# A change to a kernel

A Trainium2 kernel in raw Bass. Each change is traced through the code before it is run; then its result is given, and at the end why.

## The inputs

The reference program's inputs, by name, type and shape:

~~~text
x: float32 [128, 64, 128]
ctx_1024: float32 [128, 64, 128]
mask_BxSxS2_bf0: bool [128, 64, 64]
L0_attn_Wq: float32 [128, 128]
L0_attn_bq: float32 [128]
L0_attn_Wk: float32 [128, 128]
L0_attn_bk: float32 [128]
L0_attn_Wv: float32 [128, 128]
L0_attn_bv: float32 [128]
L0_attn_Wo: float32 [128, 128]
L0_attn_bo: float32 [128]
L0_xattn_Wq: float32 [128, 128]
L0_xattn_Wk: float32 [128, 128]
L0_xattn_Wv: float32 [128, 128]
L0_xattn_Wo: float32 [128, 128]
L0_ffn_W1: float32 [8, 512, 128]
L0_ffn_W2: float32 [8, 128, 512]
L0_ffn_Wr: float32 [8, 128]
~~~

## The kernel

This version passes the check below. Parts that the changes do not touch are left out, as marked.

~~~python
import numpy as np
import concourse.bass as bass
from concourse import mybir
from contextlib import ExitStack
F32, F16, BF16, U8, U32, I32 = (mybir.dt.float32, mybir.dt.float16, mybir.dt.bfloat16, mybir.dt.uint8, mybir.dt.uint32, mybir.dt.int32)
ACT = mybir.ActivationFunctionType
ALU = mybir.AluOpType
AX = mybir.AxisListType
B, S, D = 128, 64, 128
TOK = B * S
P = 128
NT = TOK // P
GT = 4
GTOK = GT * P
G = NT // GT
GB = GTOK // S
HB = GB // 2
E, DFF, FC = 8, 512, 4
EPS = 1e-5
WS = 64.0
IWS = 1.0 / WS
BIG = float(2.0 ** 100)
RT = 256
NTILE = 72
ROWS = NTILE * RT
KS = TOK // RT
NX = 24 + P + NTILE + KS
class Layer:
    def __init__(self, name, heads, cross, w):
        self.name, self.cross = name, cross
        self.dk = D // heads
        self.quads = heads // 4
        self.nh = self.quads * 2
        self.wq, self.wk, self.wv, self.wo = w
        self.qclasses = 4 if cross else 2
        self.class_slots = {1: (0, 1, 2, 3), 3: (4, 5), 4: (6, 7)} if cross else {0: (0, 1), 1: (4, 5, 6, 7)}
        self.masks = 8 if cross else 0
        self.qscale = IWS * float(np.float32(self.dk ** -0.5))
    def classes(self, quad):
        return 2 * (quad // 2), 2 * (quad % 2)
SELF = Layer("self", 8, False, (0, 1, 2, 3))
CROSS = Layer("cross", 16, True, (4, 5, 6, 7))
def wait(eng, sem, value):
    if isinstance(value, int) and value <= 0:
        return
    eng.wait_ge(sem, value)
def wait_apart(eng, sem, value, reached, count):
    value = value if isinstance(value, int) else eng.to_reg(value)
    eng.wait_ge(reached, count)
    wait(eng, sem, value)
def first_group(g):
    return isinstance(g, int) and g == 0
def units(layer):
    return [(u // 2, u % 2) for u in range(layer.nh)]
def program(nc, x, ctx_in, mask, wstack, biases, w1, w2, wr, const, out):
    ctx = ExitStack()
    with ctx:
        def sb(name, shape, dt):
            return ctx.enter_context(nc.sbuf_tensor(name, shape, dt))
        def sem(name):
            return ctx.enter_context(nc.semaphore(name))
        X = sb("X", [P, NT, D], F32)
        ident = sb("ident", [P, P], F32)
        cst = sb("cst", [P, NX], F32)
        Wf = sb("Wf", [P, 8, D], F32)
        Wh = sb("Wh", [P, 8, D], F16)
# ... lines 67 to 76 left out
        negI = sb("negI", [P, P], BF16)
        W1h = sb("W1h", [P, E * DFF], F16)
        W1l = sb("W1l", [P, E * DFF], F16)
        W2h = sb("W2h", [P, E * DFF], F16)
        W2l = sb("W2l", [P, E * DFF], F16)
        wst = sb("wst", [P, E * DFF], F32)
        xth = [sb(f"xth{i}", [P, GTOK], F16) for i in range(2)]
        xtl = [sb(f"xtl{i}", [P, GTOK], F16) for i in range(2)]
# ... lines 85 to 114 left out
        mhalf = sb("mhalf", [P, GT], F32)
        rstd = sb("rstd", [P, GT], F32)
        XTa = sb("XTa", [P, 2 * TOK], F16)
        xhl = XTa[:].rearrange("p (t c) -> p t c", c=2 * D)
        tri = sb("tri", [P, P], F16)
        M16 = sb("M16", [P, E * NT], F16)
        pos = [sb(f"pos{k}", [P, NT], U32) for k in range(2)]
        tabw = sb("tabw", [P, NTILE], I32)
        blank = sb("blank", [P, 2 * D], F16)
        xd = nc.dram_tensor("xd", (ROWS, 2 * D), F16).ap()
        yd = nc.dram_tensor("yd", (ROWS, D), F32).ap()
        lg, prob, hot0, hot1 = (wst[:, n * NT * E:(n + 1) * NT * E].rearrange("p (t e) -> p t e", e=E) for n in range(4))
        hot = (hot0, hot1)
        rt = wst[:, 4 * NT * E:4 * NT * E + 7 * NT].rearrange("p (r t) -> p r t", t=NT)
        yg = [[wst[:, o:o + GTOK].rearrange("p (t d) -> p t d", t=GT) for o in pair] for pair in ((0, 512), (2560, 3072))]
        kzh, kzl = ([XTa[:, n * 4 * GTOK:(n + 1) * 4 * GTOK].rearrange("p (b c s) -> p b c s", b=GB, c=4) for n in (m, m + 1)]
                    for m in (0, 2))
        s32 = pr + [xs[i][:].rearrange("p t d -> p (t d)") for i in range(2)]
        sh = pth + xth
        sl = ptl + xtl
        xt = [q[:].rearrange("p (c r) -> p c r", c=2) for q in cth + ctl]
        yb = [at[n // 2][:, 2 * (n % 2):2 * (n % 2) + 2, :] for n in range(4)]
        bank = [ctx.enter_context(nc.psum_tensor(f"bank{i}", [P, 512], F32)) for i in range(8)]
        SC, TB, PVB, M0, M1 = bank[0:2], bank[2:4], bank[4:6], bank[6], bank[7]
# ... lines 139 to 145 left out
        NAMES = ("xs xt xh xl ct ch cl q qh ql k kh klo kl kz v vh vl s mx inj ex t ph pl pv rc nm at ah al o zz st mv rs fin").split()
        sems = {la.name: {n: sem(f"{la.name}_{n}") for n in NAMES} for la in (SELF, CROSS)}
        r_xt, r_xh, r_xl, r_lg, r_hr, r_lr = (sem(n) for n in "r_xt r_xh r_xl r_lg r_hr r_lr".split())
        r_sub, r_ex, r_mk, r_m, r_rank, r_pos, r_tab, cleared = (sem(n) for n in "r_sub r_ex r_mk r_m r_rank r_pos r_tab cleared".split())
        sent = [sem(f"sent{n}") for n in range(4)]
        f_h, f_si, f_sl, f_y, f_ev, f_z, f_ac, f_st, f_mv, f_rs, f_fin, stored = (sem(n) for n in (
            "f_h f_si f_sl f_y f_ev f_z f_ac f_st f_mv f_rs f_fin stored").split())
        ld_t = [sem(f"ld_t{n}") for n in range(4)]
        st_y = [sem(f"st_y{n}") for n in range(4)]
        ld_y = [sem(f"ld_y{n}") for n in range(2)]
        block = ctx.enter_context(nc.Block())
        x_v = x.rearrange("b s d -> (b s) d").rearrange("(g t p) d -> g p t d", t=GT, p=P)
        c_v = ctx_in.rearrange("b s d -> (b s) d").rearrange("(g t p) d -> g p t d", t=GT, p=P)
        o_v = out.rearrange("b s d -> (b s) d").rearrange("(g t p) d -> g p t d", t=GT, p=P)
        m_v = mask.rearrange("(g b) q k -> g q b k", b=GB)
        def over_groups(eng, body):
            body(0, 0, G - 1)
            body(1, 1, G - 2)
            with eng.Fori(1, G // 2 - 1) as j:
                body(2 * j, 0, 2)
                body(2 * j + 1, 1, 2)
            for g in range(G - 2, G):
                body(g, g % 2, G - 1 - g)
        def vsrc(la, b2_, jp):
            return M0[S * b2_:S * b2_ + S, :].rearrange("p (n j c d) -> p n j c d", j=2, c=2, d=la.dk)[:, :, jp]
        def vdst(la, part, i, b2_, jp):
            return vz[la.name, part][i][S * jp:S * jp + S, b2_, :, jp, :, 0:la.dk]
        @block.sync
        def _(sp):
            sp.dma_start(ident[:], const[:, 0:P]).then_inc(ld_w, 16)
            sp.dma_start(cst[:], const[:, P:P + NX]).then_inc(ld_w, 16)
            sp.dma_start(Wf[:], wstack.rearrange("w p d -> p w d")).then_inc(ld_w, 16)
            sp.dma_start(Wrf[:], wr).then_inc(ld_w, 16)
            sp.dma_start(bf[0:1, :], biases).then_inc(ld_w, 16)
            sp.dma_start(bf[1:2, :], biases).then_inc(ld_w, 16)
            for g in range(2):
                sp.dma_start(X[:, g * GT:(g + 1) * GT, :], x_v[g]).then_inc(ld_x[g], 16)
            with sp.Fori(1, G // 2) as j:
                for i in range(2):
                    wait_apart(sp, ld_x[i], 16 * j, ld_x[i], 16)
                    sp.dma_start(X[:, bass.ds((2 * j + i) * GT, GT), :], x_v[bass.ds(2 * j + i, 1)].rearrange("o p t d -> p (o t) d")).then_inc(ld_x[i], 16)
            sp.dma_start(wst[:], w1).then_inc(ld_w1, 16)
            sp.wait_ge(pool_ready, POOL_READY)
            sp.dma_start(xd.rearrange("(p r) c -> p r c", p=P), blank[:].unsqueeze(1).to_broadcast([P, ROWS // P, 2 * D])).then_inc(cleared, 16)
            for g in range(2):
                sp.dma_start(cin[g][:], c_v[g]).then_inc(ld_c[g], 16)
                for c in range(2):
                    sp.dma_start(mraw[g][S * c:S * c + S], m_v[g]).then_inc(ld_m[g], 16)
            sp.wait_ge(w1_split, 2)
            sp.dma_start(wst[:], w2).then_inc(ld_w2, 16)
            sc = sems["cross"]
            with sp.Fori(1, G // 2) as j:
                for i in range(2):
                    wait_apart(sp, sc["ct"], 2 * j + i - 1, ld_x[i], 16)
                    sp.dma_start(cin[i][:], c_v[bass.ds(2 * j + i, 1)].rearrange("o p t d -> p (o t) d")).then_inc(ld_c[i], 16)
                    wait_apart(sp, mask_done, 2 * j + i - 1, ld_x[i], 16)
                    for c in range(2):
                        sp.dma_start(mraw[i][S * c:S * c + S], m_v[bass.ds(2 * j + i, 1)].rearrange("o q b k -> q (o b) k")).then_inc(ld_m[i], 16)
            def load(i):
                sp.dma_start_transpose(xt[i % 4], xd[i * RT:(i + 1) * RT, :]).then_inc(ld_t[i % 4], 16)
            def store(i):
                sp.wait_ge(f_ev, i + 1)
                sp.dma_start(yd[i * RT:(i + 1) * RT, :].rearrange("(r p) d -> p r d", p=P), yb[i % 4]).then_inc(st_y[i % 4], 16)
            for q in sent:
                sp.wait_ge(q, 16 * 32)
            for i in range(4):
                load(i)
            for i in range(NTILE):
                if i + 4 < NTILE:
                    sp.wait_ge(f_h, 2 * i + 2)
                    load(i + 4)
                store(i)
            for g in range(G):
                sp.wait_ge(f_fin, g + 1)
                sp.dma_start(o_v[g], z[:]).then_inc(stored, 16)
            sp.wait_ge(stored, 16 * G)
        @block.gpsimd
        def _(pool):
            nc.gpsimd.memset(ones2[:], 1.0).then_inc(pool_ready, 1)
            nc.gpsimd.memset(mhalf[:], -0.5).then_inc(pool_ready, 1)
            nc.gpsimd.memset(b2[:], 0.0).then_inc(pool_ready, 1)
            nc.gpsimd.memset(blank[:], 0.0).then_inc(pool_ready, 1)
            zeroed = [nc.gpsimd.memset(v[:].rearrange("p a b c d e -> p (a b c d e)"), 0.0).then_inc(pool_ready, 1)
                      for pair in vz.values() for v in pair]
            pool.wait_ge(pool_ready, 4 + len(zeroed))
            for la in (SELF, CROSS):
                for v in vz[la.name, "h"]:
                    for jp in range(2):
                        for par in range(2):
                            nc.gpsimd.memset(v[S * jp:S * jp + S, par, :, jp, :, la.dk:la.dk + 1], WS).then_inc(pool_ready, 1)
            def stage(g, i, done, transposed):
                if not isinstance(g, int) or g >= 2:
                    wait_apart(pool, transposed, g - 1, pool_ready, POOL_READY)
                nc.gpsimd.tensor_copy(xs[i][:], X[:, bass.ds(g * GT, GT), :]).then_inc(done, 1)
            def inv_std(g, stats_done, before, done):
                wait_apart(pool, stats_done, g + 1, pool_ready, POOL_READY)
                nc.gpsimd.tensor_scalar(ve[:], mv[:, :, 1], EPS, None, ALU.add).then_inc(var_eps, 1)
                pool.wait_ge(var_eps, before + g + 1)
                nc.gpsimd.tensor_tensor(rstd[:], ve[:], mhalf[:], ALU.pow).then_inc(done, 1)
            def convert(g, i):
                wait_apart(pool, ld_m[i], 16 * (g - i) + 32, pool_ready, POOL_READY)
                if not isinstance(g, int) or g >= 2:
                    wait_apart(pool, sems["cross"]["s"], (g - 1) * CROSS.nh, pool_ready, POOL_READY)
                nc.gpsimd.tensor_copy(mbf[i][:], mraw[i][:]).then_inc(mask_done, 1)
            def attention(la, before):
                s = sems[la.name]
                def ahead(g, i):
                    if not la.cross:
                        wait_apart(pool, ld_x[i], 8 * (g - i) + 16, pool_ready, POOL_READY)
                    stage(g, i, s["xs"], s["xt"])
                    if la.cross:
                        convert(g, i)
                def body(g, i, follow):
                    if follow >= 2:
                        ahead(g + 2, i)
                    if not first_group(g):
                        inv_std(g - 1, s["mv"], before, s["rs"])
                ahead(0, 0)
                ahead(1, 1)
                over_groups(pool, body)
                inv_std(G - 1, s["mv"], before, s["rs"])
            pool.wait_ge(pool_ready, POOL_READY)
            attention(SELF, 0)
            pool.wait_ge(sems["self"]["fin"], G)
            attention(CROSS, G)
            pool.wait_ge(sems["cross"]["fin"], G)
            wipe = xs[0][:].rearrange("p t d -> p (t d)")
            nc.gpsimd.memset(wipe, 1.0).then_inc(r_mk, 1)
            pool.wait_ge(r_mk, 1)
            nc.gpsimd.memset(wipe.rearrange("p (e t) -> p e t", t=NT)[:, :, 0:1], 0.0).then_inc(r_mk, 1)
            for g in range(G):
                ts = slice(g * GT, (g + 1) * GT)
                pool.wait_ge(r_hr, g + 1)
                nc.gpsimd.tensor_tensor(xhl[:, ts, D:2 * D], X[:, ts, :], xhl[:, ts, 0:D], ALU.subtract).then_inc(r_lr, 1)
            pool.wait_ge(r_lr, G)
            pool.wait_ge(r_pos, 2)
            pool.wait_ge(cleared, 16)
            for t in range(NT):
                if t % 16 == 0 and t >= 32:
                    pool.wait_ge(sent[t // 16 - 2], 16 * 32)
                for k in range(2):
                    nc.gpsimd.indirect_dma_start(out=xd, out_offset=bass.IndirectOffsetOnAxis(ap=pos[k][:, t:t + 1], axis=0),
                                                 in_=xhl[:, t, :], in_offset=None).then_inc(sent[t // 16], 16)
            def gather(g):
                if g >= 2:
                    pool.wait_ge(f_z, 2 * (g - 2) + 2)
                for t in range(GT):
                    for k in range(2):
                        n = g * GT + t
                        nc.gpsimd.indirect_dma_start(out=yg[g % 2][k][:, t, :], out_offset=None, in_=yd,
                                                     in_offset=bass.IndirectOffsetOnAxis(ap=pos[k][:, n:n + 1], axis=0)).then_inc(ld_y[g % 2], 16)
            for n in range(4):
                pool.wait_ge(st_y[n], 16 * (NTILE // 4))
            gather(0)
            gather(1)
            for g in range(G):
                if g + 2 < G:
                    gather(g + 2)
                inv_std(g, f_mv, 2 * G, f_rs)
        @block.tensor
        def _(pe):
            def three(out_, l, r, start=True, stop=True, last_inc=None, **kw):
                (lh, ll), (rh, rl) = l, r
                nc.tensor.matmul(out_, lh, rh, start=start, stop=False, **kw)
                nc.tensor.matmul(out_, lh, rl, start=False, stop=False, **kw)
                return nc.tensor.matmul(out_, ll, rh, start=False, stop=stop, **kw)
            def attention(la):
                s = sems[la.name]
                us = units(la)
                W = 4 * (la.dk + 1)
                def XT(g, i):
                    pe.wait_ge(s["xs"], g + 1)
                    wait(pe, s["vl"], g)
                    for t in range(GT):
                        m = nc.tensor.transpose(M0[:, t * P:(t + 1) * P], xs[i][:, t, :], ident[:])
                    m.then_inc(s["xt"], 1)
                def CT(g, i):
                    pe.wait_ge(ld_c[i], 8 * (g - i) + 16)
                    wait(pe, s["klo"], g)
                    wait(pe, s["zz"], g - 2)
                    for t in range(GT):
                        m = nc.tensor.transpose(M1[:, t * P:(t + 1) * P], cin[i][:, t, :], ident[:])
                    m.then_inc(s["ct"], 1)
                def proj(out_, w, r, bias, done):
                    m = three(out_, (Wh[:, w, :], Wl[:, w, :]), r, stop=bias is None)
                    if bias is not None:
                        m = nc.tensor.matmul(out_, b2[:, bias * D:(bias + 1) * D], ones2[:], start=False, stop=True)
                    m.then_inc(done, 1)
                def Qp(g, i):
                    pe.wait_ge(s["xl"], g + 1)
                    proj(M0[:], la.wq, (xth[i][:], xtl[i][:]), None if la.cross else 0, s["q"])
                def Kp(g, i):
                    if la.cross:
                        pe.wait_ge(s["cl"], g + 1)
                        proj(M1[:], la.wk, (cth[i][:], ctl[i][:]), None, s["k"])
                    else:
                        wait(pe, s["zz"], g - 2)
                        proj(M1[:], la.wk, (xth[i][:], xtl[i][:]), 1, s["k"])
                def Vp(g, i):
                    pe.wait_ge(s["ql"], g + 1)
                    src = (cth[i], ctl[i]) if la.cross else (xth[i], xtl[i])
                    for t in range(GT):
                        c = slice(t * P, (t + 1) * P)
                        m = three(M0[:, c], (src[0][:, c], src[1][:, c]), (Wh[:, la.wv, :], Wl[:, la.wv, :]), stop=la.cross)
                        if not la.cross:
                            m = nc.tensor.matmul(M0[:, c], ones2[:, 0:P], b2[:, 2 * D:3 * D], start=False, stop=True)
                    m.then_inc(s["v"], 1)
                def scores(g, u, i):
# ... lines 354 to 361 left out
                    if la.cross:
                        if u == 0:
                            pe.wait_ge(mask_done, g + 1)
                        nc.tensor.matmul(bnk[:].rearrange("p (b j k) -> p b j k", b=HB, j=2), bigI[:],
                                         mbf[i][:, half * HB:(half + 1) * HB, :].unsqueeze(2).to_broadcast([P, HB, 2, S]),
                                         start=True, stop=False, skip_group_check=True)
                    for b in range(HB):
                        bb = half * HB + b
                        l = [q[i][:, bb, qc:qc + 2, :].rearrange("p c s -> p (c s)") for q in (qzh, qzl)]
                        r = [k[i][:, bb, kc:kc + 2, :].rearrange("p c s -> p (c s)") for k in (kzh, kzl)]
                        m = three(bnk[:, b * P:(b + 1) * P], l, r, start=b == 0 and not la.cross, stop=False, skip_group_check=True)
                    m.then_inc(s["s"], 1)
                def less_max(g, u):
                    pe.wait_ge(s["mx"], g * la.nh + u + 1)
                    nc.tensor.matmul(SC[u % 2][:].rearrange("p (r k) -> p r k", k=S), negI[:],
                                     mx[u % 2][:].unsqueeze(2).to_broadcast([P, 8, S]),
                                     start=False, stop=True, skip_group_check=True).then_inc(s["inj"], 1)
                def flip(g, u, i):
                    n = g * la.nh + u
                    pe.wait_ge(s["ex"], n + 1)
                    wait(pe, s["pl"], n - 1)
                    for b in range(HB):
                        m = nc.tensor.transpose(TB[u % 2][:, b * P:(b + 1) * P], pr[u % 2][:, b * P:(b + 1) * P], ident[:])
                    m.then_inc(s["t"], 1)
                def values(g, u, i):
                    n = g * la.nh + u
                    quad, half = us[u]
                    pe.wait_ge(s["pl"], n + 1)
                    wait(pe, s["nm"], n - 1)
                    if u == 0:
                        pe.wait_ge(s["vl"], g + 1)
                    for b in range(HB):
                        bb = half * HB + b
                        c = slice(b * P, (b + 1) * P)
                        v = [vz[la.name, part][i][:, bb % 2, (bb // 2) * la.quads + quad].rearrange("p j c d -> p (j c d)") for part in "hl"]
                        m = three(PVB[u % 2][:, b * W:(b + 1) * W], (pth[u % 2][:, c], ptl[u % 2][:, c]), v)
                    m.then_inc(s["pv"], 1)
                def AT(g, i):
                    pe.wait_ge(s["nm"], (g + 1) * la.nh)
                    pe.wait_ge(s["klo"], min(g + 3, G) if isinstance(g, int) else g + 3)
                    for t in range(GT):
                        m = nc.tensor.transpose(M1[:, t * P:(t + 1) * P], at[i][:, t, :], ident[:])
                    m.then_inc(s["at"], 1)
                def O(g, i):
                    pe.wait_ge(s["al"], g + 1)
                    for t in range(GT):
                        c = slice(t * P, (t + 1) * P)
                        m = three(M1[:, c], (ath[:, c], atl[:, c]), (Wh[:, la.wo, :], Wl[:, la.wo, :]), stop=la.cross)
                        if not la.cross:
                            m = nc.tensor.matmul(M1[:, c], ones2[:, 0:P], b2[:, 3 * D:4 * D], start=False, stop=True)
                    m.then_inc(s["o"], 1)
# ... lines 413 to 465 left out
            def rows_ahead(g, i):
                if g >= 2:
                    pe.wait_ge(r_xl, g - 1)
                for t in range(GT):
                    m = nc.tensor.transpose(bank[i][:, t * P:(t + 1) * P], X[:, g * GT + t, :], ident[:])
                m.then_inc(r_xt, 1)
            def logits(g, i):
                pe.wait_ge(r_xl, g + 1)
                for t in range(GT):
                    n = g * GT + t
                    rows = [q[i][:, t * P:(t + 1) * P] for q in (xth, xtl)]
                    m = three(bank[2][:, n * E:(n + 1) * E], rows, (Wrh[:], Wrl[:]))
                m.then_inc(r_lg, 1)
# ... lines 479 to 486 left out
            H, Y = bank[0:6], bank[6:8]
            base = {}
            def cols(i, f):
                return bass.ds(base[i] + f * P, P)
            def up(i, c):
                n = 2 * i + c
                if c == 0:
                    base[i] = pe.value_load(tabw[0:1, i:i + 1], min_val=0, max_val=(E - 1) * DFF)
                    pe.wait_ge(ld_t[i % 4], 16 * (i // 4 + 1))
                if n >= 6:
                    pe.wait_ge(f_si, n - 5)
                for h in range(2):
                    w = cols(i, 2 * c + h)
                    m = three(H[n % 6][:, h * RT:(h + 1) * RT], (W1h[:, w], W1l[:, w]), (xt[i % 4][:, 0, :], xt[i % 4][:, 1, :]),
                              start=h == 0, skip_group_check=True)
                m.then_inc(f_h, 1)
            def down(i, c):
# ... lines 504 to 513 left out
                if c == 1:
                    m.then_inc(f_y, 1)
            pe.wait_ge(r_tab, 1)
            pe.wait_ge(w1_split, 2)
            pe.wait_ge(w2_split, 2)
# ... lines 519 to 526 left out
        def _(act):
            act.wait_ge(ld_w, 96)
            nc.scalar.activation(Wh[:], Wf[:], ACT.Copy, scale=WS).then_inc(wh_done, 1)
            def attention(la):
                s = sems[la.name]
                us = units(la)
                def xh(g, i):
                    act.wait_ge(s["xt"], g + 1)
                    nc.scalar.activation(xth[i][:], M0[:], ACT.Copy).then_inc(s["xh"], 1)
                def ch(g, i):
                    act.wait_ge(s["ct"], g + 1)
                    nc.scalar.activation(cth[i][:], M1[:], ACT.Copy).then_inc(s["ch"], 1)
                def qkh(g, i):
                    act.wait_ge(s["q"], g + 1)
                    nc.scalar.activation(qh[:], M0[:], ACT.Copy, scale=la.qscale).then_inc(s["qh"], 1)
                    act.wait_ge(s["k"], g + 1)
                    nc.scalar.activation(kh[:], M1[:], ACT.Copy, scale=IWS).then_inc(s["kh"], 1)
                def classes(g, i, part):
                    act.wait_ge(s["qh"], g + 1)
                    act.wait_ge(s["kh"], g + 1)
                    for c in part:
                        src, dst, c = (qh, qzh[i], c) if c < 4 else (kh, kzh[i], c - 4)
                        k = la.masks + c + (0 if src is qh else 4)
                        m = nc.scalar.activation(dst[:, :, c, :], src[:].rearrange("p (b s) -> p b s", b=GB), ACT.Copy,
                                                 scale=cst[:, k:k + 1])
                    if part[-1] == 7:
                        m.then_inc(s["kz"], 1)
                def vh(g, i):
                    act.wait_ge(s["v"], g + 1)
                    for b2_ in range(2):
                        for jp in range(2):
                            m = nc.scalar.activation(vdst(la, "h", i, b2_, jp), vsrc(la, b2_, jp), ACT.Copy)
                    m.then_inc(s["vh"], 1)
                def ex(g, u):
                    act.wait_ge(s["inj"], g * la.nh + u + 1)
                    nc.scalar.activation(pr[u % 2][:], SC[u % 2][:], ACT.Exp).then_inc(s["ex"], 1)
                def ph(g, u):
                    act.wait_ge(s["t"], g * la.nh + u + 1)
                    nc.scalar.activation(pth[u % 2][:], TB[u % 2][:], ACT.Copy).then_inc(s["ph"], 1)
                def ah(g):
                    act.wait_ge(s["at"], g + 1)
                    nc.scalar.activation(ath[:], M1[:], ACT.Copy).then_inc(s["ah"], 1)
# ... lines 569 to 623 left out
        def _(dve):
            links = [0]
            def link(ins):
                links[0] += 1
                ins.then_inc(prep, 1)
                dve.wait_ge(prep, links[0])
# ... lines 630 to 643 left out
            def split_w(dst_h, dst_l, ready, done):
                dve.wait_ge(ready, 16)
                nc.vector.tensor_scalar(dst_h[:], wst[:], WS, None, ALU.mult).then_inc(done, 1)
                dve.wait_ge(done, 1)
                nc.vector.scalar_tensor_tensor(out=dst_l[:], in0=wst[:], scalar=WS, in1=dst_h[:], op0=ALU.mult, op1=ALU.subtract).then_inc(done, 1)
            def attention(la):
                s = sems[la.name]
                us = units(la)
                W = 4 * (la.dk + 1)
                def low(dst, psum, high, scale, done):
                    nc.vector.scalar_tensor_tensor(out=dst, in0=psum, scalar=scale, in1=high, op0=ALU.mult, op1=ALU.subtract).then_inc(done, 1)
                def xl(g, i):
                    dve.wait_ge(s["xh"], g + 1)
                    nc.vector.tensor_tensor(xtl[i][:], M0[:], xth[i][:], ALU.subtract).then_inc(s["xl"], 1)
                def cl(g, i):
                    dve.wait_ge(s["ch"], g + 1)
                    nc.vector.tensor_tensor(ctl[i][:], M1[:], cth[i][:], ALU.subtract).then_inc(s["cl"], 1)
                def qkl(g, i):
                    dve.wait_ge(s["qh"], g + 1)
                    low(ql[:], M0[:], qh[:], la.qscale, s["ql"])
                    dve.wait_ge(s["kh"], g + 1)
                    low(kl[:], M1[:], kh[:], IWS, s["klo"])
                def classes(g, i, part):
                    dve.wait_ge(s["ql"], g + 1)
                    dve.wait_ge(s["klo"], g + 1)
                    for c in part:
                        src, dst, c = (ql, qzl[i], c) if c < 4 else (kl, kzl[i], c - 4)
                        k = la.masks + c + (0 if src is ql else 4)
                        m = nc.vector.tensor_scalar(dst[:, :, c, :], src[:].rearrange("p (b s) -> p b s", b=GB),
                                                    cst[:, k:k + 1], None, ALU.mult)
                    if part[-1] == 7:
                        m.then_inc(s["kl"], 1)
                def vl(g, i):
                    dve.wait_ge(s["vh"], g + 1)
                    for b2_ in range(2):
                        for jp in range(2):
                            m = nc.vector.tensor_tensor(vdst(la, "l", i, b2_, jp), vsrc(la, b2_, jp), vdst(la, "h", i, b2_, jp), ALU.subtract)
                    m.then_inc(s["vl"], 1)
                def top(g, u):
                    n = g * la.nh + u
                    dve.wait_ge(s["s"], n + 1)
                    nc.vector.tensor_reduce(mx[u % 2][:], SC[u % 2][:].rearrange("p (r k) -> p r k", k=S), AX.X, ALU.max).then_inc(s["mx"], 1)
                def pl(g, u):
                    dve.wait_ge(s["ph"], g * la.nh + u + 1)
                    nc.vector.tensor_tensor(ptl[u % 2][:], TB[u % 2][:], pth[u % 2][:], ALU.subtract).then_inc(s["pl"], 1)
# ... lines 689 to 704 left out
                def al(g):
                    dve.wait_ge(s["ah"], g + 1)
                    nc.vector.tensor_tensor(atl[:], M1[:], ath[:], ALU.subtract).then_inc(s["al"], 1)
                def xg(g):
                    return X[:, bass.ds(g * GT, GT), :]
                def stats(g):
                    dve.wait_ge(s["o"], g + 1)
                    nc.vector.scalar_tensor_tensor(out=z[:], in0=M1[:].rearrange("p (t d) -> p t d", t=GT), scalar=IWS, in1=xg(g),
                                                   op0=ALU.mult, op1=ALU.add).then_inc(s["zz"], 1)
                    dve.wait_ge(s["zz"], g + 1)
                    layer_stats(s["st"], s["mv"], g)
                def finish(g):
                    layer_norm(s["rs"], g, xg(g), s["fin"])
                def body(g, i, follow):
# ... lines 719 to 750 left out
                qkl(0, 0)
                for part in la.class_slots.values():
                    classes(0, 0, part)
                vl(0, 0)
# ... lines 755 to 762 left out
                stats(G - 1)
                finish(G - 1)
            def layer_stats(st_sem, mv_sem, g):
                for t in range(GT):
                    m = nc.vector.bn_stats(st[:, t, :], z[:, t, :])
                m.then_inc(st_sem, 1)
                wait_apart(dve, st_sem, g + 1, prep, PREP)
                for t in range(GT):
                    m = nc.vector.bn_aggr(mv[:, t, :], st[:, t, :])
                m.then_inc(mv_sem, 1)
            def layer_norm(rs_sem, g, dst, done):
                dve.wait_ge(rs_sem, g + 1)
                for t in range(GT):
                    m = nc.vector.tensor_scalar(dst[:, t, :], z[:, t, :], mv[:, t, 0:1], rstd[:, t:t + 1], ALU.subtract, ALU.mult)
                m.then_inc(done, 1)
            attention(SELF)
# ... lines 779 to 786 left out
            dve.wait_ge(r_lg, G)
            link(nc.vector.tensor_scalar(lg, bank[2][:].rearrange("p (t e) -> p t e", e=E), IWS, None, ALU.mult))
            def each(v):
                return v.unsqueeze(2).to_broadcast([P, NT, E])
            link(nc.vector.tensor_reduce(rt[:, 0], lg, AX.X, ALU.max))
            nc.vector.tensor_tensor(lg, lg, each(rt[:, 0]), ALU.subtract).then_inc(r_sub, 1)
            dve.wait_ge(r_ex, 1)
            link(nc.vector.tensor_reduce(rt[:, 1], prob, AX.X, ALU.add))
            link(nc.vector.reciprocal(rt[:, 2], rt[:, 1]))
            link(nc.vector.tensor_tensor(prob, prob, each(rt[:, 2]), ALU.mult))
            rank = cst[:, 16:24].unsqueeze(1).to_broadcast([P, NT, E])
            for k in range(2):
                top, first = rt[:, 3 + k], rt[:, 5 + k]
                link(nc.vector.tensor_reduce(top, prob, AX.X, ALU.max))
                link(nc.vector.tensor_tensor(hot[k], prob, each(top), ALU.is_equal))
                link(nc.vector.tensor_tensor(hot[k], hot[k], rank, ALU.mult))
                link(nc.vector.tensor_reduce(first, hot[k], AX.X, ALU.min))
                link(nc.vector.tensor_tensor(hot[k], rank, each(first), ALU.is_equal))
                if k == 0:
                    link(nc.vector.scalar_tensor_tensor(out=prob, in0=hot[k], scalar=-2.0, in1=prob, op0=ALU.mult, op1=ALU.add))
            def by_expert(v):
                return v.rearrange("p t e -> p e t")
            link(nc.vector.tensor_tensor(M16[:].rearrange("p (e t) -> p e t", t=NT), by_expert(hot[0]), by_expert(hot[1]), ALU.add))
            nc.vector.tensor_tensor(rt[:, 0], rt[:, 3], rt[:, 4], ALU.add).then_inc(r_m, 1)
            dve.wait_ge(r_m, 1)
            link(nc.vector.reciprocal(rt[:, 1], rt[:, 0]))
            for k in range(2):
                link(nc.vector.scalar_tensor_tensor(out=rt[:, 3 + k], in0=rt[:, 3 + k], scalar=IWS, in1=rt[:, 1], op0=ALU.mult, op1=ALU.mult))
            whole = lg.rearrange("p t e -> p (t e)")
            runs = prob.rearrange("p t e -> p (t e)")
            dve.wait_ge(r_rank, 1)
            dve.wait_ge(r_mk, 2)
            link(nc.vector.tensor_tensor_scan(runs, xs[0][:].rearrange("p t d -> p (t d)"), bank[4][:], 0.0, ALU.mult, ALU.add))
            link(nc.vector.tensor_tensor(whole, runs, bank[4][:], ALU.subtract))
            link(nc.vector.tensor_tensor(whole, whole, bank[3][:], ALU.add))
            over = wst[:, 1024 + 1536:1024 + 1536 + E * KS].rearrange("p (e k) -> p e k", k=KS)
            past = wst[0:1, 3072:3072 + NTILE * E].rearrange("p (t e) -> p t e", e=E)
            nt, cum, start = (wst[:, 3700 + o:3700 + o + E] for o in (0, E, 2 * E))
            et = wst[0:1, 3800:3800 + NTILE]
            kcol = cst[:, 24 + P + NTILE:24 + P + NTILE + KS]
            count = runs.rearrange("p (e t) -> p e t", t=NT)[:, :, NT - 1]
            link(nc.vector.memset(start, 1.0))
            link(nc.vector.tensor_tensor(over, count.unsqueeze(2).to_broadcast([P, E, KS]), kcol.unsqueeze(1).to_broadcast([P, E, KS]), ALU.is_gt))
            link(nc.vector.tensor_reduce(nt, over, AX.X, ALU.add))
            link(nc.vector.tensor_tensor_scan(cum, start, nt, 0.0, ALU.mult, ALU.add))
            link(nc.vector.tensor_tensor(start, cum, nt, ALU.subtract))
            rank_e = whole.rearrange("p (e t) -> p e t", t=NT)
            link(nc.vector.scalar_tensor_tensor(out=rank_e, in0=start.unsqueeze(2).to_broadcast([P, E, NT]), scalar=float(RT), in1=rank_e,
                                                op0=ALU.mult, op1=ALU.add))
            for k in range(2):
                link(nc.vector.tensor_tensor(hot[k], hot[k], whole.rearrange("p (e t) -> p t e", t=NT), ALU.mult))
                link(nc.vector.tensor_reduce(rt[:, 0], hot[k], AX.X, ALU.add))
                nc.vector.tensor_copy(pos[k][:], rt[:, 0]).then_inc(r_pos, 1)
                dve.wait_ge(r_pos, k + 1)
            tcol = cst[0:1, 24 + P:24 + P + NTILE]
            link(nc.vector.tensor_tensor(past, tcol.unsqueeze(2).to_broadcast([1, NTILE, E]),
                                         cum[0:1].unsqueeze(1).to_broadcast([1, NTILE, E]), ALU.is_ge))
            link(nc.vector.tensor_reduce(et, past, AX.X, ALU.add))
            nc.vector.tensor_scalar(tabw[0:1, :], et, float(E - 1), float(DFF), ALU.min, ALU.mult).then_inc(r_tab, 1)
            def low(n):
                dve.wait_ge(f_si, n + 1)
                if n >= 4:
                    dve.wait_ge(f_y, n // 2 - 1)
                nc.vector.tensor_tensor(sl[n % 4][:], s32[n % 4][:], sh[n % 4][:], ALU.subtract).then_inc(f_sl, 1)
            def evict(i):
                dve.wait_ge(f_y, i + 1)
                if i >= 4:
                    dve.wait_ge(st_y[i % 4], 16 * (i // 4))
                nc.vector.tensor_copy(yb[i % 4], bank[6 + i % 2][:, 0:RT].rearrange("p (r d) -> p r d", d=D)).then_inc(f_ev, 1)
            for i in range(NTILE):
                low(2 * i)
                low(2 * i + 1)
                if i > 0:
                    evict(i - 1)
            evict(NTILE - 1)
            def combine(g):
                dve.wait_ge(ld_y[g % 2], 128 * (g // 2 + 1))
                if g > 0:
                    dve.wait_ge(f_fin, g)
                for k in range(2):
                    if k == 1:
                        dve.wait_ge(f_z, 2 * g + 1)
                    for t in range(GT):
                        n = g * GT + t
                        m = nc.vector.scalar_tensor_tensor(out=z2[:, t, :], in0=yg[g % 2][k][:, t, :], scalar=rt[:, 3 + k, n:n + 1],
                                                           in1=(z2[:, t, :] if k else X[:, n, :]), op0=ALU.mult, op1=ALU.add)
                    m.then_inc(f_z, 1)
            def out_norm(g):
                dve.wait_ge(f_z, 2 * g + 2)
                for t in range(GT):
                    m = nc.vector.bn_stats(st[:, t, :], z2[:, t, :])
                m.then_inc(f_st, 1)
                dve.wait_ge(f_st, g + 1)
                for t in range(GT):
                    m = nc.vector.bn_aggr(mv[:, t, :], st[:, t, :])
                m.then_inc(f_mv, 1)
            def out_fin(g):
                if g > 0:
                    dve.wait_ge(stored, g * 16)
                dve.wait_ge(f_rs, g + 1)
                for t in range(GT):
                    m = nc.vector.tensor_scalar(z[:, t, :], z2[:, t, :], mv[:, t, 0:1], rstd[:, t:t + 1], ALU.subtract, ALU.mult)
                m.then_inc(f_fin, 1)
            for g in range(G):
                combine(g)
                out_norm(g)
                out_fin(g)
POOL_READY = 8 + 4 * 4 + 4
PREP = 10
SLOTS = {"self": {"QK": 0, "V": 1, "AT": 1, "O": 2, "XT": 3},
         "cross": {"QK": 0, "V": 2, "AT": 3, "O": 4, "XT": 5, "CT": 6}}
def slot(la, what):
    return SLOTS[la.name][what]
def kernel(x, ctx_1024, mask_BxSxS2_bf0, L0_attn_Wq, L0_attn_bq, L0_attn_Wk, L0_attn_bk, L0_attn_Wv, L0_attn_bv, L0_attn_Wo,
           L0_attn_bo, L0_xattn_Wq, L0_xattn_Wk, L0_xattn_Wv, L0_xattn_Wo, L0_ffn_W1, L0_ffn_W2, L0_ffn_Wr):
    import concourse.bacc as bacc
    from concourse.bass_utils import run_bass_kernel_spmd
    def by_head_pair(w, la):
        w = np.asarray(w).reshape(la.quads, 2, 2, la.dk, D)
        return w.transpose(2, 0, 1, 3, 4).reshape(D, D)
    wstack = np.stack([np.asarray(w) for w in (
        L0_attn_Wq, L0_attn_Wk, L0_attn_Wv, by_head_pair(L0_attn_Wo, SELF),
        np.asarray(L0_xattn_Wq).T, np.asarray(L0_xattn_Wk).T, np.asarray(L0_xattn_Wv).T, by_head_pair(np.asarray(L0_xattn_Wo).T, CROSS))])
    biases = np.concatenate([np.asarray(b) for b in (L0_attn_bq, L0_attn_bk, L0_attn_bv, L0_attn_bo)]).reshape(1, 4 * D)
    const = np.zeros((P, P + NX), np.float32)
    const[:, 0:P] = np.eye(P)
    for la in (SELF, CROSS):
        head = np.arange(P) // la.dk
        quad, pair, second = head // 4, head % 4 // 2, head % 2
        for c in range(4):
            const[:, P + la.masks + c] = 2 * (quad // 2) + second == c
            const[:, P + la.masks + 4 + c] = 2 * (quad % 2) + pair == c
    const[:, P + 16:P + 24] = np.arange(E) - E
    const[:, P + 24:2 * P + 24] = np.triu(np.ones((P, P)), 1)
    const[:, 2 * P + 24:2 * P + 24 + NTILE] = np.arange(NTILE)
    const[:, 2 * P + 24 + NTILE:] = np.arange(KS) * RT
    arrays = {
        "x": np.asarray(x), "ctx_in": np.asarray(ctx_1024), "mask": np.asarray(mask_BxSxS2_bf0),
        "wstack": wstack, "biases": biases,
        "w1": np.asarray(L0_ffn_W1).reshape(E * DFF, D).T,
        "w2": np.asarray(L0_ffn_W2).reshape(E, D, FC, P).transpose(3, 0, 2, 1).reshape(P, E * FC * D),
        "wr": np.asarray(L0_ffn_Wr).T, "const": const,
    }
    nc = bacc.Bacc("TRN2", target_bir_lowering=False, num_devices=1)
    feeds, args = {}, []
    for name, a in arrays.items():
        feeds[f"{name}_dram"] = np.ascontiguousarray(a)
        args.append(nc.dram_tensor(f"{name}_dram", a.shape, mybir.dt.from_np(a.dtype), kind="ExternalInput").ap())
    args.append(nc.dram_tensor("out_dram", (B, S, D), F32, kind="ExternalOutput").ap())
    program(nc, *args)
    return run_bass_kernel_spmd(nc, [feeds], core_ids=[0]).results[0]["out_dram"]
~~~

## The check

Each version is built for the chip and then run in the instruction-level simulator with its race detector on. The run must end, and the outputs must be finite and agree with the reference within bounds. A version can fail by a data race, a semaphore race, a deadlock, NaN or inf, wrong values, a read of memory that it has not written, or a refusal by the build. The simulator fills memory that was never written with NaN and refuses most reads of bytes that still belong to an earlier tile. The race detector takes semaphore waits and drains, with what follows from them, as order. Queue order serves between TensorE's matmuls and transposes, except in the row-tile case below; on another engine it does not order a compute instruction's write after an earlier compute instruction's read, whatever the distance. It also counts as data races, when nothing orders them, two engines on one PSUM bank and 32-partition quadrant, reads included; two matmuls from different row tiles of one tiling mode into one bank and quadrant; and two Pool instructions in which different Q7 cores both read or both write the same 16 partitions, the cores being counted from each operand's start partition. A wait on an engine's compute instruction covers its earlier compute instructions. Most reads of SBUF or PSUM bytes last written under another tensor's name are refused, padding included.

## Change 1, to the kernel above

~~~diff
--- before.py
+++ after.py
@@ -21,9 +21,17 @@
 IWS = 1.0 / WS
 BIG = float(2.0 ** 100)
 RT = 256
-NTILE = 72
-ROWS = NTILE * RT
+CHUNKS = ((0, 32), (32, 64))
+NC = len(CHUNKS)
+CT = [2 * (t1 - t0) * P // RT + E - 1 for t0, t1 in CHUNKS]
+CB = [sum(CT[:c]) for c in range(NC + 1)]
+NTILE = CB[NC]
 KS = TOK // RT
+DUE = {}
+for c in range(NC - 1):
+    g0, g1 = (t // GT for t in CHUNKS[c])
+    for g in range(g0, g1):
+        DUE[CB[c + 1] + 6 + (g - g0) * (CT[c + 1] - 7) // (g1 - g0)] = g
 NX = 24 + P + NTILE + KS
 class Layer:
     def __init__(self, name, heads, cross, w):
@@ -121,8 +129,8 @@
         pos = [sb(f"pos{k}", [P, NT], U32) for k in range(2)]
         tabw = sb("tabw", [P, NTILE], I32)
         blank = sb("blank", [P, 2 * D], F16)
-        xd = nc.dram_tensor("xd", (ROWS, 2 * D), F16).ap()
-        yd = nc.dram_tensor("yd", (ROWS, D), F32).ap()
+        xd = [nc.dram_tensor(f"xd{c}", (CT[c] * RT, 2 * D), F16).ap() for c in range(NC)]
+        yd = [nc.dram_tensor(f"yd{c}", (CT[c] * RT, D), F32).ap() for c in range(NC)]
         lg, prob, hot0, hot1 = (wst[:, n * NT * E:(n + 1) * NT * E].rearrange("p (t e) -> p t e", e=E) for n in range(4))
         hot = (hot0, hot1)
         rt = wst[:, 4 * NT * E:4 * NT * E + 7 * NT].rearrange("p (r t) -> p r t", t=NT)
@@ -153,6 +161,11 @@
         ld_t = [sem(f"ld_t{n}") for n in range(4)]
         st_y = [sem(f"st_y{n}") for n in range(4)]
         ld_y = [sem(f"ld_y{n}") for n in range(2)]
+        def chunk_of(t):
+            return [c for c in range(NC) if CHUNKS[c][0] <= t][-1]
+        def rows(lists, i):
+            c = [c for c in range(NC) if CB[c] <= i][-1]
+            return lists[c][(i - CB[c]) * RT:(i - CB[c] + 1) * RT, :]
         block = ctx.enter_context(nc.Block())
         x_v = x.rearrange("b s d -> (b s) d").rearrange("(g t p) d -> g p t d", t=GT, p=P)
         c_v = ctx_in.rearrange("b s d -> (b s) d").rearrange("(g t p) d -> g p t d", t=GT, p=P)
@@ -186,7 +199,8 @@
                     sp.dma_start(X[:, bass.ds((2 * j + i) * GT, GT), :], x_v[bass.ds(2 * j + i, 1)].rearrange("o p t d -> p (o t) d")).then_inc(ld_x[i], 16)
             sp.dma_start(wst[:], w1).then_inc(ld_w1, 16)
             sp.wait_ge(pool_ready, POOL_READY)
-            sp.dma_start(xd.rearrange("(p r) c -> p r c", p=P), blank[:].unsqueeze(1).to_broadcast([P, ROWS // P, 2 * D])).then_inc(cleared, 16)
+            for c in range(NC):
+                sp.dma_start(xd[c].rearrange("(p r) c -> p r c", p=P), blank[:].unsqueeze(1).to_broadcast([P, CT[c] * RT // P, 2 * D])).then_inc(cleared, 16)
             for g in range(2):
                 sp.dma_start(cin[g][:], c_v[g]).then_inc(ld_c[g], 16)
                 for c in range(2):
@@ -202,22 +216,30 @@
                     for c in range(2):
                         sp.dma_start(mraw[i][S * c:S * c + S], m_v[bass.ds(2 * j + i, 1)].rearrange("o q b k -> q (o b) k")).then_inc(ld_m[i], 16)
             def load(i):
-                sp.dma_start_transpose(xt[i % 4], xd[i * RT:(i + 1) * RT, :]).then_inc(ld_t[i % 4], 16)
+                sp.dma_start_transpose(xt[i % 4], rows(xd, i)).then_inc(ld_t[i % 4], 16)
             def store(i):
                 sp.wait_ge(f_ev, i + 1)
-                sp.dma_start(yd[i * RT:(i + 1) * RT, :].rearrange("(r p) d -> p r d", p=P), yb[i % 4]).then_inc(st_y[i % 4], 16)
-            for q in sent:
-                sp.wait_ge(q, 16 * 32)
+                sp.dma_start(rows(yd, i).rearrange("(r p) d -> p r d", p=P), yb[i % 4]).then_inc(st_y[i % 4], 16)
+            def put(g):
+                sp.wait_ge(f_fin, g + 1)
+                sp.dma_start(o_v[g], z[:]).then_inc(stored, 16)
+            def arrived(c):
+                for q in range(CHUNKS[c][0] // 16, CHUNKS[c][1] // 16):
+                    sp.wait_ge(sent[q], 16 * 32)
+            arrived(0)
             for i in range(4):
                 load(i)
             for i in range(NTILE):
                 if i + 4 < NTILE:
+                    if i + 4 in CB:
+                        arrived(CB.index(i + 4))
                     sp.wait_ge(f_h, 2 * i + 2)
                     load(i + 4)
                 store(i)
-            for g in range(G):
-                sp.wait_ge(f_fin, g + 1)
-                sp.dma_start(o_v[g], z[:]).then_inc(stored, 16)
+                if i in DUE and DUE[i] > 0:
+                    put(DUE[i] - 1)
+            for g in range(max(DUE.values()), G):
+                put(g)
             sp.wait_ge(stored, 16 * G)
         @block.gpsimd
         def _(pool):
@@ -272,19 +294,20 @@
             wipe = xs[0][:].rearrange("p t d -> p (t d)")
             nc.gpsimd.memset(wipe, 1.0).then_inc(r_mk, 1)
             pool.wait_ge(r_mk, 1)
-            nc.gpsimd.memset(wipe.rearrange("p (e t) -> p e t", t=NT)[:, :, 0:1], 0.0).then_inc(r_mk, 1)
+            for t0, _ in CHUNKS:
+                nc.gpsimd.memset(wipe.rearrange("p (e t) -> p e t", t=NT)[:, :, t0:t0 + 1], 0.0).then_inc(r_mk, 1)
             for g in range(G):
                 ts = slice(g * GT, (g + 1) * GT)
                 pool.wait_ge(r_hr, g + 1)
                 nc.gpsimd.tensor_tensor(xhl[:, ts, D:2 * D], X[:, ts, :], xhl[:, ts, 0:D], ALU.subtract).then_inc(r_lr, 1)
             pool.wait_ge(r_lr, G)
             pool.wait_ge(r_pos, 2)
-            pool.wait_ge(cleared, 16)
+            pool.wait_ge(cleared, 16 * NC)
             for t in range(NT):
                 if t % 16 == 0 and t >= 32:
                     pool.wait_ge(sent[t // 16 - 2], 16 * 32)
                 for k in range(2):
-                    nc.gpsimd.indirect_dma_start(out=xd, out_offset=bass.IndirectOffsetOnAxis(ap=pos[k][:, t:t + 1], axis=0),
+                    nc.gpsimd.indirect_dma_start(out=xd[chunk_of(t)], out_offset=bass.IndirectOffsetOnAxis(ap=pos[k][:, t:t + 1], axis=0),
                                                  in_=xhl[:, t, :], in_offset=None).then_inc(sent[t // 16], 16)
             def gather(g):
                 if g >= 2:
@@ -292,16 +315,21 @@
                 for t in range(GT):
                     for k in range(2):
                         n = g * GT + t
-                        nc.gpsimd.indirect_dma_start(out=yg[g % 2][k][:, t, :], out_offset=None, in_=yd,
+                        nc.gpsimd.indirect_dma_start(out=yg[g % 2][k][:, t, :], out_offset=None, in_=yd[chunk_of(n)],
                                                      in_offset=bass.IndirectOffsetOnAxis(ap=pos[k][:, n:n + 1], axis=0)).then_inc(ld_y[g % 2], 16)
-            for n in range(4):
-                pool.wait_ge(st_y[n], 16 * (NTILE // 4))
+            def written(c):
+                for n in range(4):
+                    pool.wait_ge(st_y[n], 16 * len(range(n, CB[c + 1], 4)))
+            written(0)
             gather(0)
             gather(1)
             for g in range(G):
+                inv_std(g, f_mv, 2 * G, f_rs)
                 if g + 2 < G:
+                    for c in range(1, NC):
+                        if (g + 2) * GT == CHUNKS[c][0]:
+                            written(c)
                     gather(g + 2)
-                inv_std(g, f_mv, 2 * G, f_rs)
         @block.tensor
         def _(pe):
             def three(out_, l, r, start=True, stop=True, last_inc=None, **kw):
@@ -815,34 +843,41 @@
             whole = lg.rearrange("p t e -> p (t e)")
             runs = prob.rearrange("p t e -> p (t e)")
             dve.wait_ge(r_rank, 1)
-            dve.wait_ge(r_mk, 2)
+            dve.wait_ge(r_mk, 1 + NC)
             link(nc.vector.tensor_tensor_scan(runs, xs[0][:].rearrange("p t d -> p (t d)"), bank[4][:], 0.0, ALU.mult, ALU.add))
             link(nc.vector.tensor_tensor(whole, runs, bank[4][:], ALU.subtract))
             link(nc.vector.tensor_tensor(whole, whole, bank[3][:], ALU.add))
             over = wst[:, 1024 + 1536:1024 + 1536 + E * KS].rearrange("p (e k) -> p e k", k=KS)
-            past = wst[0:1, 3072:3072 + NTILE * E].rearrange("p (t e) -> p t e", e=E)
-            nt, cum, start = (wst[:, 3700 + o:3700 + o + E] for o in (0, E, 2 * E))
-            et = wst[0:1, 3800:3800 + NTILE]
+            nt, cum, start, again = (wst[:, 3700 + o * NC * E:3700 + (o + 1) * NC * E] for o in range(4))
             kcol = cst[:, 24 + P + NTILE:24 + P + NTILE + KS]
-            count = runs.rearrange("p (e t) -> p e t", t=NT)[:, :, NT - 1]
-            link(nc.vector.memset(start, 1.0))
-            link(nc.vector.tensor_tensor(over, count.unsqueeze(2).to_broadcast([P, E, KS]), kcol.unsqueeze(1).to_broadcast([P, E, KS]), ALU.is_gt))
-            link(nc.vector.tensor_reduce(nt, over, AX.X, ALU.add))
-            link(nc.vector.tensor_tensor_scan(cum, start, nt, 0.0, ALU.mult, ALU.add))
+            runs_e = runs.rearrange("p (e t) -> p e t", t=NT)
+            link(nc.vector.memset(again, 1.0))
+            link(nc.vector.memset(again.rearrange("p (c e) -> p c e", e=E)[:, :, 0:1], 0.0))
+            for c, (t0, t1) in enumerate(CHUNKS):
+                ks = (t1 - t0) * P // RT
+                link(nc.vector.tensor_tensor(over[:, :, 0:ks], runs_e[:, :, t1 - 1].unsqueeze(2).to_broadcast([P, E, ks]),
+                                             kcol[:, 0:ks].unsqueeze(1).to_broadcast([P, E, ks]), ALU.is_gt))
+                link(nc.vector.tensor_reduce(nt[:, c * E:(c + 1) * E], over[:, :, 0:ks], AX.X, ALU.add))
+            link(nc.vector.tensor_tensor_scan(cum, again, nt, 0.0, ALU.mult, ALU.add))
             link(nc.vector.tensor_tensor(start, cum, nt, ALU.subtract))
             rank_e = whole.rearrange("p (e t) -> p e t", t=NT)
-            link(nc.vector.scalar_tensor_tensor(out=rank_e, in0=start.unsqueeze(2).to_broadcast([P, E, NT]), scalar=float(RT), in1=rank_e,
-                                                op0=ALU.mult, op1=ALU.add))
+            for c, (t0, t1) in enumerate(CHUNKS):
+                link(nc.vector.scalar_tensor_tensor(out=rank_e[:, :, t0:t1], in0=start[:, c * E:(c + 1) * E].unsqueeze(2).to_broadcast([P, E, t1 - t0]),
+                                                    scalar=float(RT), in1=rank_e[:, :, t0:t1], op0=ALU.mult, op1=ALU.add))
             for k in range(2):
                 link(nc.vector.tensor_tensor(hot[k], hot[k], whole.rearrange("p (e t) -> p t e", t=NT), ALU.mult))
                 link(nc.vector.tensor_reduce(rt[:, 0], hot[k], AX.X, ALU.add))
                 nc.vector.tensor_copy(pos[k][:], rt[:, 0]).then_inc(r_pos, 1)
                 dve.wait_ge(r_pos, k + 1)
-            tcol = cst[0:1, 24 + P:24 + P + NTILE]
-            link(nc.vector.tensor_tensor(past, tcol.unsqueeze(2).to_broadcast([1, NTILE, E]),
-                                         cum[0:1].unsqueeze(1).to_broadcast([1, NTILE, E]), ALU.is_ge))
-            link(nc.vector.tensor_reduce(et, past, AX.X, ALU.add))
-            nc.vector.tensor_scalar(tabw[0:1, :], et, float(E - 1), float(DFF), ALU.min, ALU.mult).then_inc(r_tab, 1)
+            for c in range(NC):
+                n = CT[c]
+                past = wst[0:1, 3072:3072 + n * E].rearrange("p (t e) -> p t e", e=E)
+                et = wst[0:1, 3900:3900 + n]
+                link(nc.vector.tensor_tensor(past, cst[0:1, 24 + P:24 + P + n].unsqueeze(2).to_broadcast([1, n, E]),
+                                             cum[0:1, c * E:(c + 1) * E].unsqueeze(1).to_broadcast([1, n, E]), ALU.is_ge))
+                link(nc.vector.tensor_reduce(et, past, AX.X, ALU.add))
+                link(nc.vector.tensor_scalar(tabw[0:1, CB[c]:CB[c + 1]], et, float(E - 1), float(DFF), ALU.min, ALU.mult))
+            nc.vector.memset(again, 0.0).then_inc(r_tab, 1)
             def low(n):
                 dve.wait_ge(f_si, n + 1)
                 if n >= 4:
@@ -853,12 +888,6 @@
                 if i >= 4:
                     dve.wait_ge(st_y[i % 4], 16 * (i // 4))
                 nc.vector.tensor_copy(yb[i % 4], bank[6 + i % 2][:, 0:RT].rearrange("p (r d) -> p r d", d=D)).then_inc(f_ev, 1)
-            for i in range(NTILE):
-                low(2 * i)
-                low(2 * i + 1)
-                if i > 0:
-                    evict(i - 1)
-            evict(NTILE - 1)
             def combine(g):
                 dve.wait_ge(ld_y[g % 2], 128 * (g // 2 + 1))
                 if g > 0:
@@ -887,10 +916,22 @@
                 for t in range(GT):
                     m = nc.vector.tensor_scalar(z[:, t, :], z2[:, t, :], mv[:, t, 0:1], rstd[:, t:t + 1], ALU.subtract, ALU.mult)
                 m.then_inc(f_fin, 1)
-            for g in range(G):
+            def finish(g):
+                if g > 0:
+                    out_fin(g - 1)
                 combine(g)
                 out_norm(g)
-                out_fin(g)
+            for i in range(NTILE):
+                low(2 * i)
+                low(2 * i + 1)
+                if i > 0:
+                    evict(i - 1)
+                if i in DUE:
+                    finish(DUE[i])
+            evict(NTILE - 1)
+            for g in range(CHUNKS[NC - 1][0] // GT, G):
+                finish(g)
+            out_fin(G - 1)
 POOL_READY = 8 + 4 * 4 + 4
 PREP = 10
 SLOTS = {"self": {"QK": 0, "V": 1, "AT": 1, "O": 2, "XT": 3},
~~~

### Trace

1. The diff in order, without judgement.
 - Constants: `CHUNKS` splits the 64 token tiles into (0,32) and (32,64). `CT`, `CB`, `NTILE`, `DUE` are derived, and `NX` grows.
 - DRAM: `xd` and `yd` become two tensors each. `chunk_of` and `rows` pick one.
 - SP: two clears on `cleared`. `load`/`store` go through `rows`. `put` and `arrived` are added, with output stores inside the tile loop.
 - Pool: reset columns in `wipe` per chunk, scatter and gather by chunk, `written(c)`, and `inv_std` moved ahead of `gather(g + 2)`.
 - DVE routing: per-chunk counts, starts, positions and `tabw`. `again` is new, and `r_tab` moves to a memset.
 - DVE tail: `finish(g)` interleaved in the tile loop, with `out_fin` delayed by one group.

2. Constants. `CT[c]` = 2·32·128/256 + 7 = 39, so `CB` = [0, 39, 78] and `NTILE` = 78. `DUE` has keys 45 + g·32//8: 45, 49, ..., 73 for groups 0..7. `NX` = 24+128+78+32 = 262. `const` is allocated as P + NX and filled with NTILE-based slices, so the layout agrees. SBUF grows by 24 bytes each in `cst` and `tabw`. The module list `CT` shares its name with `def CT(g, i)`, but that one is local to PE's `attention`.

3. Capacity. A chunk has 4096 tokens and 8192 assignments. The eight ceilings of n_e/256 add to at most 32 + 7 = 39. One expert gets at most 4096 rows, so `ks` = 16 thresholds suffice. Each table has 9984 rows, and 9984/128 = 78 is whole for the clear.

4. Ranks. `wipe` is 512 columns, set to 1, then columns t=0 and t=32 of every expert go to 0. `r_mk` reaches 3, and DVE waits `1 + NC` = 3. The two strided memsets follow `pool.wait_ge(r_mk, 1)` and touch disjoint columns. The scan computes state·mask + `bank[4]`, so it restarts at t=32. Subtracting `bank[4]` gives the prefix inside the chunk, and `bank[3]` adds the rank inside the tile. `runs_e[:, :, t1 - 1]` at 31 and 63 is then the chunk's count.

5. Starts. `again` is 16 ones, then zeros at 0 and 8. The scan over `nt` restarts at entry 8, so `cum[8:16]` counts chunk 1 alone. `nt` is written in both halves before the scan. `rank_e[:, :, t0:t1]` adds 256·start of that chunk. Positions are local to `xd[c]`, matching the indexing by `chunk_of(t)`. Values below 9984 are exact in fp32. Each step has a `link`, which closes read-after-write and the reuse of `over`.

6. Scratch columns in `wst` (4096 wide): `rt` ends at 2496, `over` is 2560..2816, `past` 3072..3384, the four vectors 3700..3764, `et` 3900..3939. None overlap. `yg[1]` covers 2560..3584, overwritten only by later gathers. `rt[3]` and `rt[4]`, needed by `combine`, lie outside every `yg` range.

7. Does `r_tab` still cover `tabw`? Both writes are linked, the second waited on, before `nc.vector.memset(again, 0.0).then_inc(r_tab, 1)`. The memset's target was last read by the linked scan. PE's `pe.wait_ge(r_tab, 1)` therefore sees all 78 entries. For chunk c, `past` compares 0..38 with that chunk's `cum`, clamped at expert 7 for spare tiles.

8. Scatter against load. `arrived(0)` waits `sent[0]`, `sent[1]` at 512, while scatters into `xd[1]` may still run. The loads of tiles 0..38 read only `xd[0]`. Load 39 comes at i=35, where `i + 4 in CB` calls `arrived(1)`. Pool waited `cleared` at 32, the full total of both clears, before any scatter, so zero rows are ordered too. The Trainium skill's DMA page warns that two DMAs in flight on one semaphore can fill each other's intermediate count; a wait for the full total is free of that.

9. Gather against store. `written(0)` waits `st_y` at 160, 160, 160, 144: tiles n, n+4, ... below 39. Could store 40 help `st_y[0]` reach 160 before store 36 lands? `evict(40)` waits `st_y[0]` at 160 before writing `yb`, and store 40 waits `f_ev`, so its increments begin later. Likewise `written(1)` has 20, 20, 19, 19 completions. Gathers of groups 0..7 read `yd[0]` while stores write `yd[1]`; group 8 starts at g=6 behind `written(1)`.

10. Progress, first due tile. At DVE i=45, tiles 0..44 are evicted and `combine(0)` waits 128 on `ld_y[0]`. Gather 0 needs stores through 38. SP needs `f_h` 78 for load 42 and then `f_ev` 39, both already met. No cycle here.

11. Progress, i=49. DVE runs `out_fin(0)`, needing `f_rs` 1. Pool's `inv_std(0)` follows gathers 0 and 1 and needs `f_mv` 1 from i=45. `combine(1)` needs gather 1. SP executes load 53, then store 49, which waits `f_ev` 50, done at DVE i=50 after `finish(1)`. `put(0)` finds `f_fin` 1 already reached. At i=53 `out_fin(1)` waits `stored` 16, and `put(0)` depends on nothing after DVE's i=50.

12. Progress, the dangerous place. Pool at g=6 runs `inv_std(6)` and then blocks in `written(1)` for tile 77. DVE at i=73 needs `f_rs` 7 (given by `inv_std(6)`), gather 7 (issued at g=5) and `stored` 96 (`put(5)` at SP i=69). All are independent of `written(1)`. It then runs to `evict(77)`; SP issues `put(6)` and the remaining stores. Pool resumes, gather 8 needs `f_z` 14, and `inv_std(7)` releases `out_fin(7)`. The move of `inv_std` ahead of the gather breaks what would be a cycle.

13. Last trips. SP's tail is `put(7)` to `put(15)`, and its loop did 0..6, so 16 outputs go out once each. `out_fin(15)` waits `stored` 240, after `put(14)`, whose `f_fin` 15 came in `finish(15)`. The final wait of 256 is met.

14. Reuse hazards with delayed `out_fin`. Does `out_norm(g)` overwrite `mv` still read by `out_fin(g-1)`? `combine(g)` waits `f_fin` at g, placed after it, which also protects `z2`. `st`: `out_fin(g-1)` waits `f_rs` g, which follows `f_mv` g, hence the earlier `bn_aggr`. `rstd` and `ve`: Pool waits `f_mv` g+1, issued after that `out_fin` completed and after its `f_rs` wait. `z`: `out_fin(g)` waits `stored` 16g, which also keeps two puts from overlapping.

15. New concurrency. `combine` now writes `z2` while tiles still run. The visible tile buffers are `pr`, `xs`, `pth`, `xth`, `ptl`, `xtl`, `cth`, `ctl`, `at`. The definition of `z2` and parts of `down` and ACT's loops are left out, so no alias can be shown or excluded. `X`, `pos`, `rt` are only read then, and `combine` touches no PSUM.

16. Weighing. The routing arithmetic, table limits, semaphore totals and three-way progress all hold on the printed lines. The riskiest new access is Pool's gather from `yd[0]` during stores, closed by `pool.wait_ge(st_y[n], 16 * len(range(n, CB[c + 1], 4)))` with `evict`'s wait keeping stores on one semaphore apart. The remaining doubt is the unseen place of `z2`. The forecast is a pass.

Verdict before the run: it passes the check (chance of passing: 85 in 100).

### Result

The version passed the check. It also gave the right result on a Trainium2 chip.

## Why change 1 passed

A near version deadlocked:

~~~text
DeadlockException: Deadlock detected!
simulate(): machine quiescent with 5 timeline(s) still parked — deadlock:
  Core 0: DVE waits for SP, SP waits for DVE.
  The program has branches, so an instruction said to be still to come may never run.
  Core 0: DVE is stuck at I-16613 (EventSemaphore, just before kernel.py:905): stored (Sem219) is 0 and must be >= 16. SP I-466 (DMACopy, kernel.py:228) would add 16, but comes 53 instructions after I-360, where SP is stuck; 15 more instructions would add to it.
[cut]
~~~

From that version to this one (the hunks that bear on the fault; 8 others are left out):

~~~diff
--- before.py
+++ after.py
@@ -27,7 +27,11 @@
 CB = [sum(CT[:c]) for c in range(NC + 1)]
 NTILE = CB[NC]
-ROWS = NTILE * RT
 KS = TOK // RT
-NX = 24 + P + NTILE + KS + NC * E
+DUE = {}
+for c in range(NC - 1):
+    g0, g1 = (t // GT for t in CHUNKS[c])
+    for g in range(g0, g1):
+        DUE[CB[c + 1] + 6 + (g - g0) * (CT[c + 1] - 7) // (g1 - g0)] = g
+NX = 24 + P + NTILE + KS
 class Layer:
     def __init__(self, name, heads, cross, w):
@@ -207,8 +217,11 @@
                         sp.dma_start(mraw[i][S * c:S * c + S], m_v[bass.ds(2 * j + i, 1)].rearrange("o q b k -> q (o b) k")).then_inc(ld_m[i], 16)
             def load(i):
-                sp.dma_start_transpose(xt[i % 4], xd[i * RT:(i + 1) * RT, :]).then_inc(ld_t[i % 4], 16)
+                sp.dma_start_transpose(xt[i % 4], rows(xd, i)).then_inc(ld_t[i % 4], 16)
             def store(i):
                 sp.wait_ge(f_ev, i + 1)
-                sp.dma_start(yd[i * RT:(i + 1) * RT, :].rearrange("(r p) d -> p r d", p=P), yb[i % 4]).then_inc(st_y[i % 4], 16)
+                sp.dma_start(rows(yd, i).rearrange("(r p) d -> p r d", p=P), yb[i % 4]).then_inc(st_y[i % 4], 16)
+            def put(g):
+                sp.wait_ge(f_fin, g + 1)
+                sp.dma_start(o_v[g], z[:]).then_inc(stored, 16)
             def arrived(c):
                 for q in range(CHUNKS[c][0] // 16, CHUNKS[c][1] // 16):
@@ -224,7 +237,8 @@
                     load(i + 4)
                 store(i)
-            for g in range(G):
-                sp.wait_ge(f_fin, g + 1)
-                sp.dma_start(o_v[g], z[:]).then_inc(stored, 16)
+                if i in DUE and DUE[i] > 0:
+                    put(DUE[i] - 1)
+            for g in range(max(DUE.values()), G):
+                put(g)
             sp.wait_ge(stored, 16 * G)
         @block.gpsimd
@@ -311,4 +325,5 @@
             gather(1)
             for g in range(G):
+                inv_std(g, f_mv, 2 * G, f_rs)
                 if g + 2 < G:
                     for c in range(1, NC):
@@ -316,5 +331,4 @@
                             written(c)
                     gather(g + 2)
-                inv_std(g, f_mv, 2 * G, f_rs)
         @block.tensor
         def _(pe):
@@ -906,12 +918,8 @@
                 m.then_inc(f_fin, 1)
             def finish(g):
+                if g > 0:
+                    out_fin(g - 1)
                 combine(g)
                 out_norm(g)
-                out_fin(g)
-            due = {}
-            for c in range(NC - 1):
-                g0, g1 = (t // GT for t in CHUNKS[c])
-                for g in range(g0, g1):
-                    due[CB[c + 1] + 6 + (g - g0) * (CT[c + 1] - 7) // (g1 - g0)] = g
             for i in range(NTILE):
                 low(2 * i)
@@ -919,9 +927,10 @@
                 if i > 0:
                     evict(i - 1)
-                if i in due:
-                    finish(due[i])
+                if i in DUE:
+                    finish(DUE[i])
             evict(NTILE - 1)
             for g in range(CHUNKS[NC - 1][0] // GT, G):
                 finish(g)
+            out_fin(G - 1)
 POOL_READY = 8 + 4 * 4 + 4
 PREP = 10
~~~

The version was most likely to break where DVE now waits for output stores while tiles still run. `out_fin` waits `dve.wait_ge(stored, g * 16)`, and the one `z` makes that wait necessary.

In the near version `finish(g)` already ran inside the tile loop, but SP issued its output stores only in `for g in range(G):` after all tiles. At i=49, `out_fin(1)` needed `stored` 16. SP could not leave the loop, likely because `store(49)` waited `f_ev` 50, which DVE gives only after `finish(1)`. The message fits: `stored` is 0 and must be >= 16, the first DMA that adds to it comes 53 instructions after SP's stuck I-360, and 15 more follow, sixteen in all.

Here `if i in DUE and DUE[i] > 0:` with `put(DUE[i] - 1)` issues `put(0)` at SP i=49. `out_fin(0)` runs at DVE i=49, and `out_fin(1)` waits only at i=53. `DUE` is shared, so both engines agree.

A second cycle sat behind the first (not run): the old Pool order put `inv_std(6)` after `written(1)`, which needs tile 77, while DVE's `out_fin(6)` in the loop needs `f_rs` 7. `inv_std` ahead of `gather(g + 2)` removes it.

The trace in hindsight. The forecast was right. Steps 11 and 12 decide it: step 11 shows that "`put(0)` depends on nothing after DVE's i=50", the exact edge that was closed into a cycle in the near version, and step 12 finds the `written(1)` cycle. Step 16 names a gather as the riskiest access instead, though the near run points at `stored`. 39 tiles per chunk, `st_y` totals 160, 160, 160, 144, then 20, 20, 19, 19 stores, `stored` 96 at i=73 and sixteen puts all hold. Step 4's meaning for `bank[3]` and `bank[4]`, and step 15's `z2`, rested on left-out lines. The pass settles both for the simulator, and the right result on the chip agrees.

To carry over. When one engine's epilogue moves into a loop that another engine also paces, list each semaphore it waits on and check that the incrementing instruction sits at a loop trip which the waiting engine has already enabled. Do this for every engine in the ring, here SP's `put` and Pool's `inv_std`.
